# A change to a kernel

A Trainium2 kernel in Tile for eight cores. Each change is traced through the code before it is run; then its result is given, and at the end why.

## The inputs

From the reference program:

~~~python
kernel_name = 'mk_hybrid_d1_jaxref_r8_ff60ff'
~~~

The reference program's inputs, by name, type and shape, before any split over the cores:

~~~text
L0_attn_a_x: bfloat16 [8, 256, 256]
L0_attn_a_q_a_w: bfloat16 [192, 256]
L0_attn_a_q_b_w: bfloat16 [2048, 192]
L0_attn_a_kv_a_w: bfloat16 [128, 256]
L0_attn_a_kv_b_w: bfloat16 [3072, 64]
L0_attn_a_o_w: bfloat16 [256, 2048]
L0_attn_b_wq: bfloat16 [256, 16, 128]
L0_attn_b_wk: bfloat16 [256, 16, 128]
L0_attn_b_wv: bfloat16 [256, 16, 128]
L0_attn_b_wo: bfloat16 [16, 128, 256]
L0_ffn_Wg: bfloat16 [8, 256, 256]
L0_ffn_Wu: bfloat16 [8, 256, 256]
L0_ffn_Wd: bfloat16 [8, 256, 256]
L0_ffn_Wr: bfloat16 [256, 8]
L0_ffn_temperature: bfloat16 [1]
~~~

## The kernel

This version passes the check below.

~~~python
from collections import deque
import numpy as np
import ml_dtypes
from concourse import mybir
import concourse.bass as bass
F = mybir.dt.float32
B = mybir.dt.bfloat16
A = mybir.ActivationFunctionType
O = mybir.AluOpType
E = mybir.EngineType
BF = ml_dtypes.bfloat16
CENTER = 1.0 / np.e
LOWER = 0.5 - np.log(4.0 / 3.0)
def input_shard_spec():
    every = ("core_a", "core_b", "hbm")
    return {"L0_attn_a_x": (every, None, None), "L0_attn_a_o_w": (None, every)}
def _consts():
    ident = np.eye(128, dtype=np.float32)
    perm = np.zeros((128, 384), np.float32)
    for j in range(64):
        perm[j, j] = perm[j, 64 + j] = 1.0
        perm[64 + j, 128 + j] = perm[64 + j, 192 + j] = 1.0
    for i in range(32):
        for base in (256, 320):
            perm[64 + 2 * i + 1, base + 2 * i] = -1.0
            perm[64 + 2 * i, base + 2 * i + 1] = 1.0
    t = np.arange(256, dtype=np.float32)[None, :]
    tha = (1.0 / 10000.0 ** (np.arange(0, 64, 2, dtype=np.float32) / 64)).astype(np.float32)
    anga = tha[(np.arange(128) % 64) // 2][:, None] * t
    thb = np.power(np.float32(10000.0), -np.arange(64, dtype=np.float32) / 64)
    angb = thb[np.arange(128) % 64][:, None] * t
    c0 = np.concatenate([ident, perm], 1).astype(BF)
    c1 = np.concatenate([np.cos(anga), np.sin(anga), np.cos(angb), np.sin(angb), -np.sin(angb)], 1).astype(BF)
    return c0, c1
def kernel(tc, ins, outs):
    nc = tc.nc
    V, S, G, T = nc.vector, nc.scalar, nc.gpsimd, nc.tensor
    out = outs[0]
    c0, c1 = _consts()
    c0d = nc.inline_tensor(c0, name="const_perm")
    c1d = nc.inline_tensor(c1, name="const_rope")
    with tc.sbuf_pool(name="wts", bufs=1) as wp, tc.sbuf_pool(name="acts", bufs=1) as ap_, \
            tc.sbuf_pool(name="work", bufs=4) as wk, tc.sbuf_pool(name="work6", bufs=6) as wk6, tc.sbuf_pool(name="work8", bufs=10) as w8, tc.sbuf_pool(name="work2", bufs=2) as w2p, tc.sbuf_pool(name="small", bufs=4) as sm, tc.psum_pool(name="ps", bufs=8) as pp:
        def ps(shape, dt=F):
            return pp.tile(shape, dt, tag="ps", name="ps")
        def bc(ap, n):
            return ap.unsqueeze(1).to_broadcast([128, n, ap.shape[-1]])
        ow = wp.tile([128, 2, 256], B, name="ow")
        nc.gpsimd.dma_start(out=ow[:], in_=ins["L0_attn_a_o_w"].rearrange("(c p) f -> p c f", p=128))
        kvbv = wp.tile([128, 2, 64], B, name="kvbv")
        pid = nc.gpsimd.partition_id()
        mine_v = ins["L0_attn_a_kv_b_w"].rearrange("(r i j) c -> r j i c", i=2, j=192)[bass.ds(pid, 1), 64:192]
        nc.gpsimd.dma_start(out=kvbv[:], in_=mine_v.rearrange("o j i c -> (o j) i c"))
        x0 = ap_.tile([128, 2, 256], B, name="x0")
        nc.sync.dma_start(out=x0[:], in_=ins["L0_attn_a_x"][0].rearrange("(t p) e -> p t e", p=128))
        C0 = wp.tile([128, 512], B, name="C0")
        nc.scalar.dma_start(out=C0[:], in_=c0d[:, :])
        kva = wp.tile([128, 256], B, name="kva")
        nc.sync.dma_start(out=kva[:], in_=ins["L0_attn_a_kv_a_w"][:, :])
        qa = wp.tile([96, 2, 256], B, name="qa")
        nc.scalar.dma_start(out=qa[:], in_=ins["L0_attn_a_q_a_w"].rearrange("(t p) e -> p t e", p=96))
        kvb = ins["L0_attn_a_kv_b_w"].rearrange("(h j) c -> j h c", j=192)
        bd = wp.tile([128, 16, 128], B, name="bd")
        nc.scalar.dma_start(out=bd[0:64, :, 0:64], in_=kvb[0:64])
        qb = [wp.tile([128, 4, 192], B, name=f"qb{g}") for g in range(4)]
        qbv = ins["L0_attn_a_q_b_w"].rearrange("(h p) r -> p h r", p=128)
        C1 = wp.tile([128, 5, 256], B, name="C1")
        c1v = c1d[:, :].rearrange("p (a t) -> p a t", a=5)
        for g in range(4):
            nc.sync.dma_start(out=qb[g][:], in_=qbv[:, g * 4:(g + 1) * 4, :])
            if g == 0:
                nc.sync.dma_start(out=C1[:, 0:2, :], in_=c1v[:, 0:2, :])
        wr = wp.tile([128, 2, 8], B, name="wr")
        nc.sync.dma_start(out=wr[:], in_=ins["L0_ffn_Wr"].rearrange("(c p) e -> p c e", p=128))
        tmp_t = wp.tile([128, 1], B, name="tmp_t")
        nc.sync.dma_start(out=tmp_t[:], in_=ins["L0_ffn_temperature"][None, :].to_broadcast([128, 1]))
        wg = wp.tile([128, 2, 8, 256], B, name="wg")
        wu = wp.tile([128, 2, 8, 256], B, name="wu")
        wd = wp.tile([128, 2, 8, 256], B, name="wd")
        for e0 in (0, 4):
            for wt, nm in ((wg, "L0_ffn_Wg"), (wu, "L0_ffn_Wu"), (wd, "L0_ffn_Wd")):
                for c in range(2):
                    nc.sync.dma_start(out=wt[:, c, e0:e0 + 4, :],
                                      in_=ins[nm][e0:e0 + 4].rearrange("e (c p) f -> c p e f", p=128)[c])
        nc.sync.dma_start(out=C1[:, 2:5, :], in_=c1v[:, 2:5, :])
        wq = wp.tile([128, 2, 2, 16, 64], B, name="wq")
        wk_ = wp.tile([128, 2, 2, 16, 64], B, name="wk")
        wv = wp.tile([128, 2, 2048], B, name="wv")
        wo = wp.tile([128, 16, 256], B, name="wo")
        for wt, nm in ((wq, "L0_attn_b_wq"), (wk_, "L0_attn_b_wk")):
            src = ins[nm].rearrange("(c p) h (eo d) -> c p eo h d", p=128, eo=2)
            for c in range(2):
                for eo in range(2):
                    nc.sync.dma_start(out=wt[:, c, eo], in_=src[c][:, eo])
        nc.sync.dma_start(out=wv[:], in_=ins["L0_attn_b_wv"].rearrange("(c p) h d -> p c (h d)", p=128))
        nc.sync.dma_start(out=wo[:], in_=ins["L0_attn_b_wo"].rearrange("h p m -> p h m"))
        ident = C0[:, 0:128]
        perm = C0[:, 128:512]
        cosa, sina, cosb = C1[:, 0, :], C1[:, 1, :], C1[:, 2, :]
        sinpm = C1[:, 3:5, :]
        msched = tc.manual_schedule(engines={E.PE, E.Activation, E.DVE, E.Pool})
        msched.__enter__()
        wrm = wp.tile([128, 512], B, name="wrm")
        V.memset(wrm[:], 0.0)
        mhalf = wp.tile([128, 1], F, name="mhalf")
        G.memset(mhalf[:], -0.5)
        V.memset(bd[0:64, :, 64:128], 0.0)
        V.memset(bd[64:128, :, 0:64], 0.0)
        m8c = [wp.tile([128, 8], F, name=f"m8c{i}") for i in range(2)]
        for m in m8c:
            V.memset(m[:], -2.0)
        cbias = wp.tile([128, 1], F, name="cbias")
        V.memset(cbias[:], 0.5 - CENTER)
        dmy = wp.tile([128, 1], F, name="dmy")
        V.memset(dmy[:], 0.0)
        cv = ap_.tile([128, 2, 65], B, name="cv")
        vs = [ap_.tile([128, 16, 129], B, name=f"vs{t}") for t in range(2)]
        wr32 = wp.tile([128, 2, 8], F, name="wr32")
        id32 = wp.tile([128, 128], F, name="id32")
        hrtmp = wp.tile([128, 1], F, name="hrtmp")
        def preload(func):
            S.activation(sm.tile([128, 1], F, name="dmo", tag="dmo")[:], dmy[:], func)
        pw_ = ps([128, 512])
        def warm(n):
            for _ in range(n):
                T.matmul(pw_[:], lhsT=wrm[:, 0:128], rhs=wrm[:], start=True, stop=True)
        bg = deque()
        def tick(n=1):
            for _ in range(n):
                if bg:
                    bg.popleft()()
        def flush():
            while bg:
                tick()
        def ln_ops(xt, xn):
            st = sm.tile([128, 6], F, name="st", tag="st")
            mv = sm.tile([128, 2], F, name="mv", tag="mv")
            rs = sm.tile([128, 1], F, name="rs", tag="rs")
            return [
                lambda: V.bn_stats(st[:], xt),
                lambda: V.bn_aggr(mv[:], st[:]),
                lambda: (V.tensor_scalar(rs[:], mv[:, 1:2], 1e-5, None, op0=O.add),
                         G.tensor_tensor(rs[:], rs[:], mhalf[:], op=O.pow)),
                lambda: V.tensor_scalar(xn[:], xt, mv[:, 0:1], rs[:], op0=O.subtract, op1=O.mult),
            ]
        def lnT(xn, xnT, x32=None):
            pt = ps([128, 2, 128], xn.dtype)
            for c in range(2):
                T.transpose(pt[:, c, :], xn[:, c * 128:(c + 1) * 128], ident if x32 is None else id32[:])
            S.copy(xnT, pt[:])
            if x32 is not None:
                S.copy(x32, pt[:])
        def route_ops(x32, t, wb):
            def tl(nm, n=8):
                return sm.tile([128, n], F, name=nm, tag="r_" + nm)
            th, nd, m1, w0, mx, mr, fb, se = [tl(n) for n in ("th", "nd", "m1", "w0", "mx", "mr", "fb", "se")]
            tt = tl("tt", 16)
            ws, ne, S1 = [tl(n, 1) for n in ("ws", "ne", "S1")]
            w = sm.tile([128, 8], B, name="w", tag="r_w")
            def spread(e0):
                pw = ps([128, 4, 128])
                for j in range(4):
                    T.matmul(pw[:, j, :], lhsT=w[:, e0 + j:e0 + j + 1].to_broadcast([128, 128]), rhs=ident, start=True, stop=True)
                S.copy(wb[:, e0:e0 + 4, :], pw[:])
            def first():
                z = ps([128, 8])
                for c in range(2):
                    T.matmul(z[:], lhsT=x32[:, c, :], rhs=wr32[:, c, :], start=c == 0, stop=c == 1)
                S.activation(th[:], z[:], A.Tanh, scale=hrtmp[:])
            return [
                first,
                lambda: (S.activation(nd[:], th[:], A.Abs, scale=0.5, bias=cbias[:]),
                         V.tensor_scalar(m1[:], th[:], 2.0 * LOWER - 1.0, None, op0=O.is_ge)),
                lambda: (S.activation(tt[:, 0:8], nd[:], A.Tanh, scale=5.0),
                         S.activation(tt[:, 8:16], nd[:], A.Tanh, scale=0.5 / 0.3),
                         V.scalar_tensor_tensor(m1[:], th[:], 0.0, m1[:], op0=O.is_le, op1=O.mult)),
                lambda: V.tensor_scalar(tt[:], tt[:], 1.0, 0.5, op0=O.add, op1=O.mult),
                lambda: V.reciprocal(tt[:], tt[:]),
                lambda: (V.max(mx[:], tt[:, 8:16]),
                         V.scalar_tensor_tensor(w0[:], tt[:, 0:8], 1.0, m1[:], op0=O.subtract, op1=O.mult, accum_out=ws[:])),
                lambda: V.tensor_copy(m8c[t][:, 0:2], mx[:, 0:2]),
                lambda: (V.match_replace(out=mr[:], in_to_replace=m8c[t][:], in_values=tt[:, 8:16], imm_value=1.0),
                         V.tensor_scalar(ne[:], ws[:], 1e-8, None, op0=O.is_lt)),
                lambda: V.tensor_tensor(fb[:], tt[:, 8:16], mr[:], op=O.subtract),
                lambda: V.scalar_tensor_tensor(se[:], fb[:], ne[:], w0[:], op0=O.mult, op1=O.add, accum_out=S1[:]),
                lambda: V.tensor_scalar(S1[:], S1[:], 1e-8, None, op0=O.max),
                lambda: V.reciprocal(S1[:], S1[:]),
                lambda: V.tensor_scalar(w[:], se[:], S1[:], None, op0=O.mult),
            ], (lambda: spread(0), lambda: spread(4))
        def gu(xnT, e, hU, between=lambda: None):
            pg = ps([128, 2, 2, 128])
            for i, wt in enumerate((wg, wu)):
                for f in range(2):
                    for c in range(2):
                        T.matmul(pg[:, i, f, :], lhsT=wt[:, c, e, f * 128:(f + 1) * 128], rhs=xnT[:, c, :], start=c == 0, stop=c == 1)
            sg = wk6.tile([128, 2, 128], B, name="sg", tag="s1")
            S.activation(sg[:], pg[:, 0], A.Silu)
            between()
            V.tensor_tensor(hU[:], pg[:, 1], sg[:], op=O.mult)
        def weigh(en, hT, hU, wb, e):
            en.tensor_tensor(hT[:], hU[:], bc(wb[:, e, :], 2), op=O.mult)
        def down(po, hT, e):
            for f in range(2):
                T.matmul(po[:], lhsT=hT[:, f, :], rhs=wd[:, f, e, :], start=e == 0 and f == 0, stop=e == 7 and f == 1)
        def ffn_plain(xs, xo):
            for t in range(2):
                xn = w2p.tile([128, 256], F, name="xnp", tag="accP0")
                xnT = wk.tile([128, 2, 128], B, name="xnTp", tag="t1")
                x32 = w2p.tile([128, 2, 128], F, name="x32p", tag="accP1")
                wb = wk.tile([128, 8, 128], B, name="wbp", tag="wbp", bufs=1)
                for op in ln_ops(xs[t][:], xn):
                    op()
                lnT(xn, xnT[:], x32[:])
                ops, sp = route_ops(x32, t, wb)
                for op in (*ops, *sp):
                    op()
                po = ps([128, 256])
                for e in range(8):
                    hT = wk.tile([128, 2, 128], B, name="hTp", tag="t2")
                    gu(xnT, e, hT)
                    weigh(V, hT, hT, wb, e)
                    down(po, hT, e)
                V.tensor_tensor(xo[t][:], po[:], xs[t][:], op=O.add)
        def ffn(xs, xo, first, mid, pool_until, lnT1_at, z1_at, s0_at, s1_at, after=None, next_ln=None, fill=0, per=lambda n: 0 if n == 6 else 2 if n < 12 else 3):
            N = 16
            xn = [w2p.tile([128, 256], F, name="xn32", tag="xn32") for _ in range(2)]
            xnT = [w2p.tile([128, 2, 128], B, name="xnT", tag="xnTf") for _ in range(2)]
            x32 = [w2p.tile([128, 2, 128], F, name="x32", tag="x32") for _ in range(2)]
            wb = [w2p.tile([128, 8, 128], B, name="wb", tag="wb") for _ in range(2)]
            hU, hT, po = {}, {}, {}
            first(xn[0])
            lnT(xn[0], xnT[0][:], x32[0][:])
            l1 = ln_ops(xs[1][:], xn[1])
            (r0, s0), (r1, s1) = [route_ops(x32[t], t, wb[t]) for t in range(2)]
            todo_w, todo_d = deque(), deque()
            n = 0
            while n < N or todo_w or todo_d:
                if n == 1:
                    bg.extend(r0)
                if n == lnT1_at:
                    warm(fill)
                    lnT(xn[1], xnT[1][:], x32[1][:])
                if n == z1_at:
                    bg.extend(r1)
                if n == s1_at:
                    flush()
                    for f in s1:
                        f()
                if n == s0_at:
                    for f in s0:
                        f()
                nd = len(todo_d)
                for _ in range(per(n)):
                    if not todo_w or n < (s0_at if todo_w[0] < 8 else s1_at):
                        break
                    m = todo_w.popleft()
                    hT[m] = wk.tile([128, 2, 128], B, name="hT", tag="s3")
                    weigh(G if m % 2 == 0 and m < pool_until else V, hT[m], hU.pop(m), wb[m // 8], m % 8)
                    todo_d.append(m)
                mid(n, l1)
                if n < N:
                    hU[n] = w8.tile([128, 2, 128], B, name="hU", tag="s2")
                    todo_w.append(n)
                    gu(xnT[n // 8], n % 8, hU[n], lambda: tick(1))
                    if n == N - 1 and after is not None:
                        preload(after)
                for _ in range(min(per(n), nd)):
                    m = todo_d.popleft()
                    t, e = divmod(m, 8)
                    if e == 0:
                        po[t] = ps([128, 256])
                    down(po[t], hT.pop(m), e)
                    if e == 7:
                        V.tensor_tensor(xo[t][:], po[t][:], xs[t][:], op=O.add)
                        if t == 0 and next_ln is not None:
                            bg.extendleft(next_ln[::-1])
                            tick(2)
                    tick(1)
                tick(2)
                n += 1
            flush()
        warm(6)
        xnA = [w2p.tile([128, 256], B, name="xnb", tag="xnb") for t in range(2)]
        la, lb = [ln_ops(x0[:, t, :], xnA[t]) for t in range(2)]
        la[0](); lb[0](); la[1](); lb[1](); la[2](); lb[2]()
        V.tensor_copy(bd[64:128, :, 64:128], ident[64:128, 64:128].unsqueeze(1).to_broadcast([64, 16, 64]))
        la[3](); lb[3]()
        G.memset(cv[:, :, 64:65], 1.0)
        for t in range(2):
            G.memset(vs[t][:, :, 128:129], 1.0)
        qaT = wp.tile([128, 2, 256], B, name="qaT")
        kw = wp.tile([128, 2, 384], B, name="kw")
        for c in range(2):
            pk = ps([128, 384])
            T.matmul(pk[:], lhsT=kva[:, c * 128:(c + 1) * 128], rhs=perm, start=True, stop=True)
            S.copy(kw[:, c, :], pk[:])
        pt = ps([128, 2, 192], B)
        for c in range(2):
            for t in range(2):
                T.transpose(pt[:, c, t * 96:(t + 1) * 96], qa[:, t, c * 128:(c + 1) * 128], ident[0:96, 0:96])
        S.copy(qaT[:, :, 0:192], pt[:])
        S.copy(qaT[:, :, 192:256], pt[:, :, 128:192])
        wvo = wp.tile([128, 8, 256], B, name="wvo")
        def prep_wvo():
            po = ps([128, 2, 256], B)
            for i in range(2):
                for c in range(2):
                    T.transpose(po[:, i, c * 128:(c + 1) * 128], ow[:, c, i * 128:(i + 1) * 128], ident)
            owT = wp.tile([128, 2, 256], B, name="owT")
            V.tensor_copy(owT[:], po[:])
            yield
            pw = ps([128, 256])
            for i in range(2):
                T.matmul(pw[64 * i:64 * i + 64, :], lhsT=kvbv[:, i, :], rhs=owT[:, i, :], start=True, stop=True)
            wm = wp.tile([128, 256], B, name="wm")
            S.copy(wm[:], pw[:])
            with tc.collective(replica_groups=[list(range(8))], shared_outs=[wvo[:]], sems=1) as cc:
                cc.remote_dma_broadcast_einops(wvo[:], wm[:], remote_sem=cc.sems[0], repeat="R p f -> S p R f")
                cc.wait_inc(cc.sems[0], 16, acquire=[wvo[:]])
            yield
        share = prep_wvo()
        next(share)
        xnTa = ap_.tile([128, 2, 256], B, name="xnTa")
        for t in range(2):
            lnT(xnA[t], xnTa[:, :, t * 128:(t + 1) * 128])
        w2a = [wp.tile([128, 2, 4, 64], B, name=f"w2a{g}") for g in range(4)]
        w2b = [wp.tile([128, 4, 64], B, name=f"w2b{g}") for g in range(4)]
        def w2prep(*gs):
            for g in gs:
                pa = ps([128, 4, 2, 64])
                for j in range(4):
                    T.matmul(pa[:, j], lhsT=qb[g][:, j, 0:128], rhs=bd[:, 4 * g + j, :], start=True, stop=True)
                S.copy(w2a[g][:].rearrange("p k h d -> p h k d"), pa[:])
            for g in gs:
                pb = ps([128, 4, 64])
                for j in range(4):
                    for k in range(2):
                        T.matmul(pb[64 * k:64 * k + 64, j], lhsT=qb[g][:, j, 128:192], rhs=bd[:, 4 * g + j, 64 * k:64 * k + 64], start=True, stop=True)
                V.tensor_copy(w2b[g][:], pb[:])
        pq = ps([128, 2, 256])
        for m in range(2):
            for c in range(2):
                T.matmul(pq[:, m, :], lhsT=qaT[:, c, m * 128:(m + 1) * 128], rhs=xnTa[:, c, :], start=c == 0, stop=c == 1)
        xq = ap_.tile([128, 2, 256], B, name="xq")
        S.copy(xq[:], pq[:])
        w2prep(0)
        next(share)
        pkk = ps([128, 2, 256])
        pkc = ps([128, 512])
        for m in range(2):
            for c in range(2):
                T.matmul(pkk[:, m, :], lhsT=kw[:, c, (m + 1) * 128:(m + 2) * 128], rhs=xnTa[:, c, :], start=c == 0, stop=c == 1)
        for c in range(2):
            T.matmul(pkc[:, 0:256], lhsT=kw[:, c, 0:128], rhs=xnTa[:, c, :], start=c == 0, stop=c == 1)
        for t in range(2):
            for c in range(2):
                T.matmul(pkc[:, 256 + t * 64:256 + (t + 1) * 64], lhsT=xnTa[:, c, t * 128:(t + 1) * 128], rhs=kw[:, c, 0:64], start=c == 0, stop=c == 1)
        kc = ap_.tile([128, 256], B, name="kc")
        k1 = ap_.tile([128, 256], B, name="k1")
        k2 = ap_.tile([128, 256], B, name="k2")
        kt_ = ap_.tile([128, 4, 256], B, name="kt")
        V.tensor_tensor(kt_[:, 0:2, :], pkk[:], bc(cosa, 2), op=O.mult)
        V.tensor_tensor(kt_[:, 2:4, :], pkk[:], bc(sina, 2), op=O.mult)
        S.copy(kc[:], pkc[:, 0:256])
        S.copy(cv[:, :, 0:64], pkc[:, 256:384].rearrange("p (t c) -> p t c", t=2))
        V.tensor_tensor(k1[:], kt_[:, 0, :], kt_[:, 3, :], op=O.add)
        V.tensor_tensor(k2[:], kt_[:, 2, :], kt_[:, 1, :], op=O.subtract)
        pta, on, oTa, ptb, onb, oTb = [], [], [], [], [], []
        def alloc_a():
            pta[:] = [[ap_.tile([128, 2, 2, 128], B, name=f"pta{t}_{i}", tag=f"pt{8 * t + i}") for i in range(8)] for t in range(2)]
            on[:] = [ap_.tile([128, 16, 64], B, name=f"ona{t}", tag=f"on{t}") for t in range(2)]
            oTa[:] = [ap_.tile([128, 8, 128], B, name=f"oTa{t}", tag=f"oT{t}") for t in range(2)]
        def alloc_b():
            ptb[:] = [[ap_.tile([128, 4 - 2 * t, 128 * (t + 1)], B, name=f"ptb{t}_{i}", tag=f"pt{8 * t + i}") for i in range(4 + 4 * t)] for t in range(2)]
            onb[:] = [ap_.tile([128, 16, 128], B, name=f"onb{t}", tag=f"on{t}") for t in range(2)]
            oTb[:] = [ap_.tile([128, 16, 128], B, name=f"oTb{t}", tag=f"oT{t}") for t in range(2)]
        alloc_a()
        recA = ap_.tile([128, 2, 16], F, name="recA")
        qs = {}
        def a_q(*gs):
            pcr = {g: (ps([128, 2, 256]), ps([128, 2, 256])) for g in gs}
            for g in gs:
                pc, pr = pcr[g]
                for j in range(2):
                    T.matmul(pc[:, j], lhsT=w2a[g][:, 0, 2 * j:2 * j + 2, :], rhs=xq[:, 0, :], start=j == 0, stop=False)
                    T.matmul(pr[:, j], lhsT=w2a[g][:, 1, 2 * j:2 * j + 2, :], rhs=xq[:, 0, :], start=j == 0, stop=False)
            for g in gs:
                pc, pr = pcr[g]
                for j in range(2):
                    T.matmul(pc[:, j], lhsT=w2b[g][0:64, 2 * j:2 * j + 2, :], rhs=xq[0:64, 1, :], start=False, stop=j == 1)
                    T.matmul(pr[:, j], lhsT=w2b[g][64:128, 2 * j:2 * j + 2, :], rhs=xq[64:128, 1, :], start=False, stop=j == 1)
                qc = wk.tile([128, 2, 256], B, name="qc", tag="t1")
                q1 = wk.tile([128, 2, 256], B, name="q1", tag="t2")
                q2 = wk.tile([128, 2, 256], B, name="q2", tag="t3")
                S.copy(qc[:], pc[:])
                V.tensor_tensor(q1[:], pr[:], bc(cosa, 2), op=O.mult)
                V.tensor_tensor(q2[:], pr[:], bc(sina, 2), op=O.mult)
                qs[g] = (qc, q1, q2)
        def a_pt(t, h, kt):
            return pta[t][2 * (h // 4) + h % 2][:, (h % 4) // 2, kt, :]
        def a_s(t, j):
            sc = [ps([128, 2, 2, 128]) for _ in range(2)]
            for a in range(2):
                for k in range(2):
                    for n, (kk, qq) in enumerate(zip((kc, k1, k2), qs[j])):
                        for h in range(2):
                            r = slice(64 * h, 64 * h + 64)
                            T.matmul(sc[h][:, a, k, :], lhsT=kk[r, k * 128:(k + 1) * 128], rhs=qq[r, a, t * 128:(t + 1) * 128], start=n == 0, stop=n == 2)
            for h in range(2):
                S.activation(pta[t][2 * j + h][:], sc[h][:], A.Exp)
        def a_av(t, j):
            po = ps([128, 4, 65])
            for i in range(4):
                for k in range(2):
                    T.matmul(po[:, i, :], lhsT=a_pt(t, 4 * j + i, k), rhs=cv[:, k, :], start=k == 0, stop=k == 1)
            rc = recA[:, t, 4 * j:4 * j + 4]
            V.reciprocal(rc, po[:, :, 64])
            V.tensor_tensor(on[t][:, 4 * j:4 * j + 4, :], po[:, :, 0:64], rc.unsqueeze(2).to_broadcast([128, 4, 64]), op=O.mult)
        def a_T(t, p0, np_):
            pt = ps([128, np_, 128], B)
            for j in range(np_):
                p = p0 + j
                T.transpose(pt[:, j, :], on[t][:, 2 * p:2 * p + 2, :], ident)
            (V.tensor_copy if t == 0 else S.copy)(oTa[t][:, p0:p0 + np_, :], pt[:])
        po_a = {}
        def a_o(t, p0, np_, xin, xo):
            if p0 == 0:
                po_a[t] = ps([128, 256])
            for p in range(p0, p0 + np_):
                T.matmul(po_a[t][:], lhsT=oTa[t][:, p, :], rhs=wvo[:, p, :], start=p == 0, stop=p == 7)
            if p0 + np_ == 8:
                V.tensor_tensor(xo[:], po_a[t][:], xin, op=O.add)
        def xt(nm, dt=F):
            return [ap_.tile([128, 256], dt, name=f"{nm}_{t}") for t in range(2)]
        x1, x2, x3, mine = xt("x1"), xt("x2"), xt("x3"), xt("mine", B)
        def a_to(t, j):
            a_o(t, 2 * j, 2, x0[:, t, :], x1[t])
        w2prep(1)
        a_q(0)
        w2prep(2, 3)
        a_q(1)
        a_s(0, 0)
        a_q(2)
        a_s(0, 1)
        a_av(0, 0)
        a_q(3)
        a_s(0, 2)
        a_av(0, 1)
        a_T(0, 0, 2)
        a_s(0, 3)
        a_s(1, 0)
        a_av(0, 2)
        a_T(0, 2, 2)
        a_av(0, 3)
        a_to(0, 0)
        V.tensor_copy(id32[:], ident)
        V.tensor_copy(wr32[:], wr[:])
        V.reciprocal(hrtmp[:], tmp_t[:])
        V.tensor_scalar(hrtmp[:], hrtmp[:], 0.5, None, op0=O.mult)
        a_s(1, 1)
        a_T(0, 4, 2)
        a_T(0, 6, 2)
        a_s(1, 2)
        a_to(0, 1)
        a_av(1, 0)
        a_to(0, 2)
        a_s(1, 3)
        preload(A.Silu)
        a_to(0, 3)
        a_T(1, 0, 2)
        def first1(xn):
            ops = ln_ops(x1[0][:], xn)
            for f in ops[:3]:
                f()
            a_av(1, 1)
            warm(3)
            ops[3]()
            a_av(1, 2)
            a_T(1, 2, 2)
            warm(1)
        cnt = wp.tile([128, 4], F, name="cnt")
        ones = wp.tile([128, 1], F, name="ones")
        V.memset(ones[:], 1.0)
        flag = wp.tile([1, 1], mybir.dt.int32, name="flag")
        def in_range(i, r):
            n = r.shape[1]
            ge = sm.tile([128, 32], F, name="ge", tag="ge")
            V.tensor_scalar(ge[:, 0:n], r, 1e-20, None, op0=O.is_ge)
            V.scalar_tensor_tensor(ge[:, 0:n], r, 1e20, ge[:, 0:n], op0=O.is_le, op1=O.mult, accum_out=cnt[:, i:i + 1])
        def find_flag():
            pf = ps([128, 1])
            for i in range(3):
                T.matmul(pf[0:1, :], lhsT=cnt[:, i:i + 1], rhs=ones[:], start=i == 0, stop=i == 2)
            V.tensor_scalar(flag[:], pf[0:1, :], 8191.5, None, op0=O.is_lt)
        xnB = [w2p.tile([128, 256], B, name="xnb", tag="xnb") for t in range(2)]
        xnTb = [ap_.tile([128, 2, 128], B, name=f"xnTb{t}") for t in range(2)]
        lnB = ln_ops(x2[0][:], xnB[0])
        def mid1(n, l1):
            if n == 0:
                a_to(1, 0)
                a_av(1, 3)
                a_T(1, 4, 2)
            if n == 1:
                a_to(1, 1)
                a_T(1, 6, 2)
                a_to(1, 2)
            if n == 2:
                a_to(1, 3)
                for f in l1[:3]:
                    f()
            if n == 3:
                l1[3]()
            if n == 15:
                lnB[3]()
            if n == 16:
                lnT(xnB[0], xnTb[0][:])
            if n >= 16:
                b_step(next(steps))
            if n == 17:
                in_range(0, recA[:].rearrange("p a b -> p (a b)"))
        steps = iter(range(25))
        alloc_b()
        recB = ap_.tile([128, 2, 16], F, name="recB")
        qk2 = [ap_.tile([128, 2, 2, 2, 256], B, name=f"qk{i}", tag=f"big{i}") for i in range(4)]
        qk = [qk2[p // 2][:, p % 2] for p in range(8)]
        def b_qk(p, t, pool_add):
            ts = slice(t * 128, (t + 1) * 128)
            pe = ps([128, 2, 2, 128])
            for i, wt in enumerate((wq, wk_)):
                for eo in range(2):
                    for c in range(2):
                        T.matmul(pe[:, i, eo, :], lhsT=wt[:, c, eo, 2 * p:2 * p + 2, :], rhs=xnTb[t][:, c, :], start=c == 0, stop=c == 1)
            qe = wk.tile([128, 4, 128], B, name="qe", tag="t1")
            ca = wk.tile([128, 2, 2, 128], B, name="ca", tag="t2")
            sb_ = wk.tile([128, 2, 2, 128], B, name="sb_", tag="t3")
            S.copy(qe[:], pe[:].rearrange("p a b t -> p (a b) t"))
            def mul():
                V.tensor_tensor(ca[:].rearrange("p a b t -> p (a b) t"), qe[:], bc(cosb[:, ts], 4), op=O.mult)
                V.tensor_tensor(sb_[:], qe[:].rearrange("p (a b) t -> p a b t", a=2), sinpm[:, :, ts].unsqueeze(1).to_broadcast([128, 2, 2, 128]), op=O.mult)
            def add():
                (G if pool_add else V).tensor_tensor(qk[p][:, :, :, ts], ca[:], sb_[:, :, ::-1, :], op=O.add)
            return mul, add
        def b_v(t, g):
            pv = ps([128, 512])
            for c in range(2):
                T.matmul(pv[:], lhsT=xnTb[t][:, c, :], rhs=wv[:, c, g * 512:(g + 1) * 512], start=c == 0, stop=c == 1)
            S.copy(vs[t][:, 4 * g:4 * g + 4, 0:128], pv[:].rearrange("p (h d) -> p h d", h=4))
        def b_pt(t, h, kt):
            n = 8 - 4 * t
            return ptb[t][2 * (h // n) + h % 2][:, (h % n) // 2, kt * 128:(kt + 1) * 128]
        def b_s(t, j):
            np_ = 4 - 2 * t
            sc = [ps([128, np_, t + 1, 128]) for _ in range(2)]
            for a in range(np_):
                for kt in range(t + 1):
                    for eo in range(2):
                        for h in range(2):
                            r = slice(64 * h, 64 * h + 64)
                            T.matmul(sc[h][:, a, kt, :], lhsT=qk[np_ * j + a][r, 1, eo, kt * 128:(kt + 1) * 128],
                                     rhs=qk[np_ * j + a][r, 0, eo, t * 128:(t + 1) * 128], start=eo == 0, stop=eo == 1)
            for h in range(2):
                pt = ptb[t][2 * j + h]
                S.activation(pt[:], sc[h][:].rearrange("p a k q -> p a (k q)"), A.Exp, scale=1.0 / 128.0)
                dg = pt[:, :, t * 128:(t + 1) * 128]
                G.affine_select(dg, dg, pattern=[[0, np_], [1, 128]], compare_op=O.is_ge, fill=0.0, base=0, channel_multiplier=-1)
        def b_av(t, p):
            po = ps([128, 2, 129])
            for i in range(2):
                for kt in range(t + 1):
                    T.matmul(po[:, i, :], lhsT=b_pt(t, 2 * p + i, kt), rhs=vs[kt][:, 2 * p + i, :], start=kt == 0, stop=kt == t)
            rc = recB[:, t, 2 * p:2 * p + 2]
            V.reciprocal(rc, po[:, :, 128])
            return lambda: V.tensor_tensor(onb[t][:, 2 * p:2 * p + 2, :], po[:, :, 0:128], rc.unsqueeze(2).to_broadcast([128, 2, 128]), op=O.mult)
        def b_T(t, h0, nh):
            pT = ps([128, nh, 128], B)
            for j in range(nh):
                T.transpose(pT[:, j, :], onb[t][:, h0 + j, :], ident)
            S.copy(oTb[t][:, h0:h0 + nh, :], pT[:])
        po_b = {}
        def b_o(t, h0, nh):
            if h0 == 0:
                po_b[t] = ps([128, 256])
            for h in range(h0, h0 + nh):
                T.matmul(po_b[t][:], lhsT=oTb[t][:, h, :], rhs=wo[:, h, :], start=h == 0, stop=h == 15)
            if h0 + nh == 16:
                V.tensor_tensor(x3[t][:], po_b[t][:], x2[t][:], op=O.add)
        adds = deque()
        def b_step(n):
            late = []
            if n == 7:
                flush()
                lnT(xnB[1], xnTb[1][:])
            if n < 16:
                mul, add = b_qk(n % 8, n // 8, n % 2 == 0)
            for t in range(2):
                m = n - 8 * t
                if t == 0:
                    if m in (6, 10):
                        b_s(0, (m - 6) // 4)
                    for p in {8: (0,), 9: (1,), 10: (2,), 11: (3,), 12: (4, 5), 13: (6, 7)}.get(m, ()):
                        late.append(b_av(0, p))
                else:
                    if 4 <= m <= 10 and m % 2 == 0:
                        b_s(t, (m - 4) // 2)
                    if 6 <= m <= 13:
                        late.append(b_av(t, m - 6))
                if m in ((10, 12, 13, 14) if t == 0 else (9, 11, 13, 14)):
                    b_T(t, 4 * {9: 0, 10: 0, 11: 1, 12: 1, 13: 2, 14: 3}[m], 4)
                if m in ((11, 13, 14, 15) if t == 0 else (10, 12, 14, 15)):
                    b_o(t, 4 * {10: 0, 11: 0, 12: 1, 13: 1, 14: 2, 15: 3}[m], 4)
            if n < 16 and n % 2 == 1:
                b_v(n // 8, (n % 8) // 2)
            tick(1)
            if adds:
                adds.popleft()()
            if n < 16:
                mul()
                adds.append(add)
            for f in late:
                f()
            tick(1)
        ffn(x1, x2, first1, mid1, 8, 7, 8, 8, 14, A.Exp, lnB[:3], per=lambda n: 4 if n < 11 else 3)
        bg.extend(ln_ops(x2[1][:], xnB[1]))
        for n in range(next(steps), 17):
            b_step(n)
        def first2(xn):
            ops = ln_ops(x3[0][:], xn)
            for f in ops[:3]:
                f()
            b_step(17)
            ops[3]()
            b_step(18)
            preload(A.Silu)
            b_step(19)
        def mid2(n, l1):
            if n < 5:
                b_step(20 + n)
            if n == 2:
                in_range(1, recB[:, 0, :])
            if n == 4:
                for f in l1[:3]:
                    f()
            if n == 5:
                l1[3]()
            if n == 6:
                in_range(2, recB[:, 1, :])
            if n == 9:
                find_flag()
        def softmax_T(sc, dst, t, scale, causal):
            sf = w2p.tile([128, 256], F, name="sf", tag="es")
            V.tensor_scalar(sf[:], sc, scale, None, op0=O.mult)
            if causal:
                G.affine_select(sf[:], sf[:], pattern=[[-1, 256]], compare_op=O.is_ge, fill=-1e30, base=t * 128, channel_multiplier=1)
            nm = sm.tile([128, 1], F, name="nm", tag="st")
            V.tensor_reduce(nm[:], sf[:], axis=mybir.AxisListType.X, op=O.max)
            V.tensor_scalar(nm[:], nm[:], -1.0, None, op0=O.mult)
            pe = w2p.tile([128, 256], B, name="pe", tag="xnb")
            S.activation(pe[:], sf[:], A.Exp, bias=nm[:])
            for k in range(2):
                if dst(k) is not None:
                    pt = ps([128, 128], B)
                    T.transpose(pt[:], pe[:, k * 128:(k + 1) * 128], ident)
                    V.tensor_copy(dst(k), pt[:])
        def with_max():
            alloc_a()
            for h16 in range(16):
                j, a, h = h16 // 4, (h16 % 4) // 2, h16 % 2
                if h16 % 4 == 0:
                    a_q(j)
                r = slice(64 * h, 64 * h + 64)
                for t in range(2):
                    sc = ps([128, 256])
                    for n, (kk, qq) in enumerate(zip((kc, k1, k2), qs[j])):
                        T.matmul(sc[:], lhsT=qq[r, a, t * 128:(t + 1) * 128], rhs=kk[r, :], start=n == 0, stop=n == 2)
                    softmax_T(sc[:], lambda k: a_pt(t, h16, k), t, 1.0, False)
            for t in range(2):
                for j in range(4):
                    a_av(t, j)
                a_T(t, 0, 4)
                a_T(t, 4, 4)
                for j in range(4):
                    a_to(t, j)
            ffn_plain(x1, x2)
            alloc_b()
            xnB = [w2p.tile([128, 256], B, name="xnb", tag="xnb") for t in range(2)]
            for t in range(2):
                for op in ln_ops(x2[t][:], xnB[t]):
                    op()
                lnT(xnB[t], xnTb[t][:])
                for p in range(8):
                    mul, add = b_qk(p, t, False)
                    mul()
                    add()
                for g in range(4):
                    b_v(t, g)
            for h in range(16):
                p, r = h // 2, slice(64 * (h % 2), 64 * (h % 2) + 64)
                for t in range(2):
                    ts = slice(t * 128, (t + 1) * 128)
                    sc = ps([128, 256])
                    for eo in range(2):
                        T.matmul(sc[:], lhsT=qk[p][r, 0, eo, ts], rhs=qk[p][r, 1, eo, :], start=eo == 0, stop=eo == 1)
                    softmax_T(sc[:], lambda k: b_pt(t, h, k) if k <= t else None, t, 1.0 / 128.0, True)
            for t in range(2):
                for p in range(8):
                    b_av(t, p)()
                b_T(t, 0, 8)
                b_T(t, 8, 8)
                b_o(t, 0, 8)
                b_o(t, 8, 8)
        ffn(x3, mine, first2, mid2, 8, 8, 8, 6, 13, fill=2)
        msched.__exit__(None, None, None)
        rv = nc.values_load(flag[0:1, 0:1], engines=[E.PE, E.Activation, E.DVE, E.Pool, E.SP], min_val=0, max_val=1)
        with tc.If(rv != 0, preferred_fallthrough_block=False):
            with tc.For_i(0, 1, iteration_sync="reg_based"):
                with_max()
                ffn_plain(x3, mine)
        every = [ap_.tile([128, 8, 256], B, name=f"every{t}", tag=f"big{t}") for t in range(2)]
        parts = [(0, slice(0, 128)), (1, slice(0, 64)), (1, slice(64, 128))]
        with tc.collective(replica_groups=[list(range(8))], shared_outs=[every[0][:], every[1][:]], sems=3) as cc:
            for i, (t, p) in enumerate(parts):
                cc.remote_dma_broadcast_einops(every[t][p], mine[t][p], remote_sem=cc.sems[i], repeat="R p f -> S p R f")
            for i, (t, p) in enumerate(parts):
                cc.wait_inc(cc.sems[i], 16, acquire=[every[t][p]])
        for t, p in parts:
            nc.sync.dma_start(out=out.rearrange("r (t p) e -> t p r e", p=128)[t][p], in_=every[t][p])
~~~

## The check

Each version is built for the chip and then run in the instruction-level simulator with its race detector on. The run must end, and the outputs must be finite and agree with the reference within bounds. A version can fail by a data race, a semaphore race, a deadlock, NaN or inf, wrong values, a read of memory that it has not written, or a refusal by the build. The simulator fills memory that was never written with NaN and refuses most reads of bytes that still belong to an earlier tile. Tile gives a tile its slot at its first write; tiles of one tag take their slots in the order in which the code first writes them, while other ready work may be reordered; a deadlock over slots is found when the kernel is built.

## Change 1, to the kernel above

~~~diff
--- before.py
+++ after.py
@@ -512,9 +512,9 @@
                 l1[3]()
             if n == 15:
                 lnB[3]()
-            if n == 16:
+            if n == 15:
                 lnT(xnB[0], xnTb[0][:])
-            if n >= 16:
+            if n >= 15:
                 b_step(next(steps))
             if n == 17:
                 in_range(0, recA[:].rearrange("p a b -> p (a b)"))
~~~

### Trace

1. Hunk one, in `mid1`: `lnT(xnB[0], xnTb[0][:])` moves from trip `n == 16` to `n == 15`. `b_step(next(steps))` starts at `n >= 15`. Touched, among others: `xnB[0]` (tag "xnb"), `xnTb[0]`, "ps" PSUM tiles, wk tags t1/t2/t3, `qk` (tags "big"), `vs[0]`, `adds`, `bg`, and the iterator `steps`.

2. Is `xnB[0]` written before the transposes? `lnB[3]()` stands directly above under the same `n == 15`, and it writes `xn`. It needs `lnB[:3]`, so the trips of the first `ffn` are run with `s0_at` 8, `s1_at` 14 and `per` 4 below 11, else 3.
   - n=8: weighs 0..3, nd=0, no downs.
   - n=9: weighs 4..7, nd=4, downs 0..3.
   - n=10: `todo_w[0]` is 8 and 10 < 14, so no weigh; downs 4..7. At e=7 `x2[0]` is written, `bg.extendleft(next_ln[::-1])` puts the three ops at the head in order, `tick(2)` runs two and `tick(1)` runs the third.
   
   Mean and rstd are thus issued five trips before n=15.

3. Can the leftover `bg` hold something that `tick` inside the earlier `b_step(0)` runs wrongly? `r1` is extended at n=8 and drained by ticks by n=10, and `bg` is empty after `flush()` at n=14. Nothing is added between, so `bg` is empty at n=15 and those ticks do nothing.

4. Rest of the loop: n=14 weighs 8,9,10 with nd=0. n=15 weighs 11,12,13, then mid, gu(15), downs 8..10. n=16 weighs 14,15, downs 11..13. n=17 downs 14,15 and writes `x2[1]`. The loop ends with n=18. So `mid1` is called for 15, 16, 17: steps 0, 1, 2 instead of 0, 1 at 16, 17.

5. Does the step numbering stay whole? After `ffn`, `for n in range(next(steps), 17)` begins at 3 and ends at 16. Steps 17 to 19 are literal in `first2`, and 20 to 24 in `mid2`. Each step runs once, and `range(25)` is not exhausted.

6. Does any of steps 0..2 need `x2[1]` or `xnTb[1]`? `b_qk(n % 8, n // 8, ...)` gives t=0 for n<8; `b_v` at step 1 uses t=0. `xnTb[1]` is made at `n == 7` after `flush()`. The `bg.extend(ln_ops(x2[1][:], xnB[1]))` comes after the `ffn` and before step 3. Steps 3 and 4 give four ticks for four ops, and step 7 flushes anyway. That dependency remains in order.

7. PSUM slots: can the earlier b tiles jam the 8 "ps" slots under the manual order? `pw_` stays live for the later `warm(fill)`. At n=15 PE writes `pt` (one bf16 tile), `pe` (2*2*128*4 = 2048 bytes, one bank), `pg` (2048 bytes), and only afterwards `po[1]`. With `pw_` that is five. `pt` is freed by `S.copy(xnT, pt[:])`, `pe` by `S.copy(qe[:], ...)`, and `pg` by Silu and the DVE multiply, all issued after their PE writers with no dependence on later PE work. At n=16, `pe` and `pv` join `po[1]` and `pw_`. At n=17 only `pe` joins. No cycle is formed.

8. SBUF slots: `qe`, `ca`, `sb_` have four slots each. `mul` runs within the step and `add` is popped in the next, so two sets of `ca`/`sb_` live at most. `ffn` uses s1, s2, s3 and xnTf, not t1..t3, and hU liveness is unchanged as weighs precede `mid`. The a-phase users of t1..t3 ended in scores before. `qk` is first written by step 0's `add`, now at n=16, by Pool, then by DVE; each reads `ca` and `sb_` already issued.

9. Activation: the new ACT work at n=15 is copies before `A.Silu`; `preload(after)` with Exp still follows gu(15). The Trainium skill says copy is filler in every table set, and a load precedes each activation that needs one. The first Exp of `b_s` is at step 6, after the loop.

10. `in_range(0, ...)` at n=17 reads `recA`, completed by `a_av(1, 3)` at n=0. `cosb` and `sinpm` come from a sync DMA into C1, and `wq`, `wk_`, `wv` likewise; Tile tracks these tile reads, so earlier use only waits. The sync queue has no dependence on this trip.

11. Weighing: no fault appears. The riskiest new access is the transpose of `xnB[0]` at n=15; the preceding `lnB[3]()` closes it, with its statistics issued at n=10. The forecast is a pass with unchanged arithmetic.

Verdict before the run: it passes the check (chance of passing: 95 in 100).

### Result

The version deadlocked.

~~~text
concourse.bass_interp.DeadlockException: Deadlock detected!
Tile hT_1238 (needed by I-1239, InstTensorTensor from kernel.py::201) is waiting for a slot of tag 's3' of pool 'work' (bufs=4); all of that tag's slots are held by hT_1217, hT_1219, hT_1221, hT_1236.
If the tiles on a line above must be live at the same time, raise bufs= for their tag or give some of them another tag.
Core 0, ins I-1241, InstTensorTensor from kernel.py::201 deadlocked waiting for instruction I-1239, InstTensorTensor from kernel.py::201 to start in instruction I-1241
Core 0, ins I-1242, InstTensorScalarPtr from kernel.py::144 deadlocked waiting for instruction I-1241, InstTensorTensor from kernel.py::201 to start in instruction I-1242
Core 0, ins I-1244, InstMatmult from kernel.py::149 deadlocked waiting for instruction I-1242, InstTensorScalarPtr from kernel.py::144 to complete in instruction I-1244
Core 0, ins I-1245, InstMatmult from kernel.py::149 deadlocked waiting for instruction I-1242, InstTensorScalarPtr from kernel.py::144 to complete in instruction I-1245
Core 0, ins I-1245, InstMatmult from kernel.py::149 deadlocked waiting for instruction I-1244, InstMatmult from kernel.py::149 to start in instruction I-1245
Core 0, ins I-1246, InstTensorCopy from kernel.py::150 deadlocked waiting for instruction I-1244, InstMatmult from kernel.py::149 to complete in instruction I-1246
Core 0, ins I-1246, InstTensorCopy from kernel.py::150 deadlocked waiting for instruction I-1245, InstMatmult from kernel.py::149 to complete in instruction I-1246
Core 0, ins I-1248, InstMatmult from kernel.py::532 deadlocked waiting for instruction I-1246, InstTensorCopy from kernel.py::150 to complete in instruction I-1248
Core 0, ins I-1248, InstMatmult from kernel.py::532 deadlocked waiting for instruction I-1244, InstMatmult from kernel.py::149 to start in instruction I-1248
Core 0, ins I-1248, InstMatmult from kernel.py::532 deadlocked wa
~~~

## Trying a fix

Tag `s3` has four slots. Trip 14 weighs 8, 9 and 10 with `nd` 0, so no `down` frees them. Trip 15 weighs 11, filling the tag (hT_1217, 1219, 1221, 1236), and weigh 12 (hT_1238, I-1239) needs `down` 8. DVE queues weigh 13 (I-1241) and `lnB[3]()` (I-1242) behind it. The moved `lnT` puts its transposes I-1244 and I-1245, which need I-1242, before trip 15's downs on PE; copy I-1246 and `b_qk` matmul I-1248 follow. The message is cut there; `down` 8 likely stands in its unseen part. The new `if n == 15:` over `lnT` closes the cycle. The repair must put `lnB[3]()` ahead of trip 15's weighs on DVE: `mid1` at trip 14 does so, without a fifth slot.

~~~diff
--- before.py
+++ after.py
@@ -511,5 +511,5 @@
             if n == 3:
                 l1[3]()
-            if n == 15:
+            if n == 14:
                 lnB[3]()
             if n == 15:
~~~

At trip 14 the normalisation follows only weighs 8 to 10, which need three `s3` slots; its statistics were issued at trip 10. The transposes can then run while weigh 12 waits, and PE reaches `down` 8. Trip 16's weigh 15 waits for `down` 11, but steps 1's PE work needs only ACT copies. PSUM holds about five of eight slots. The remaining risk is a hidden slot wait; it looks small. Chance of passing: 93 in 100.

The patched version passed the check.

The pass confirms that moving `lnB[3]()` to trip 14 removes the deadlock, and no second fault showed in the check; the patched version was not run on a chip. The patch cures the fault for the check and keeps the earlier `lnT` and `b_step`. It gives up only DVE's former order: the normalisation now stands ahead of trip 14's `gu` multiply and trip 15's weighs. The try says more than the code does where it says that the repair "must" stand ahead of trip 15's weighs. To leave the cycle, `lnB[3]()` has only to precede weigh 12 on DVE, and six slots of `s3` would also let it issue. A fifth slot alone would not, because weigh 13 would then wait for `down` 8 in place of weigh 12. The last link, that `down` 8 stands behind the transposes on PE, is read from the code and not from a printed line of the message.

## Why change 1 failed

The deciding rule, from the message and `manual_schedule`: each engine keeps the code's order, so an instruction waiting for a slot holds all that follows it on its engine. Before the change the transposes stood in trip 16, behind trip 15's downs on PE. On DVE, `lnB[3]()` already preceded weighs 14 and 15, so the wait of weigh 15 for `down` 11 could not hold the transposes.

On a chip. The build stops while the instructions are being ordered, so no program exists and nothing reaches a chip.

The trace in hindsight. Step 8 stopped short. It said, truly, "`ffn` uses s1, s2, s3 and xnTf, not t1..t3" and then said nothing more of s3. It did not ask whether the change delays the release of s3 tiles, although step 4 already had the numbers: three tiles left from trip 14 and three more weighed before `mid`, against `bufs=4`. That is harmless only while PE can reach the downs.

Step 7 is false where it ends "No cycle is formed." It followed PSUM consumers but not the input of the transposes. Its "no dependence on later PE work" is false too: the DVE multiply that frees `pg` of trip 15 stands behind weigh 12, which waits for a `down` that PE issues after `pg`.

Step 2 found that `lnB[3]()` stands directly above `lnT`, yet did not look at what precedes that op on DVE under `manual_schedule`. Step 11 repeats the error: its "no fault appears" is false, and so is its claim that the preceding `lnB[3]()` closes the riskiest access. Queueing DVE and PE side by side for trip 15 would have shown the loop. In the patched version the line stands one trip earlier, ahead of the stalled weigh.

To carry over. When work is moved earlier on an in-order engine, list which pool slots the instructions now behind it release, and check that its inputs do not stand, directly or through a chain over other engines, behind an instruction waiting for one of those slots.
